# A change to a kernel

A Trainium2 kernel in Tile. Each change is traced through the code before it is run; then its result is given, and at the end why.

## The inputs

From the reference program:

~~~python
kernel_name = 'mk_adj_resnorm_d2_adj_128_e95858'
def setup_inputs(seed: int = 0):
    np.random.seed(seed)
    _w = jnp.asarray
    def _rec_inputs():
        import jax
        import jax.numpy as jnp
        _gk = jax.random.key(seed)
        x = -0.000929 + 1 * jax.random.normal(jax.random.fold_in(_gk, 1), (3327, 128), jnp.float32)
        _w = (1.0 + jnp.arange(3327, dtype=jnp.float32)) ** -0.5
        _w = _w / _w.mean()
        _pij = jnp.clip(0.00480914 * _w[:, None] * _w[None, :], 0.0, 1.0)
        _a = jax.random.uniform(jax.random.fold_in(_gk, 2), (3327, 3327)) < _pij
        _a = jnp.logical_or(_a, jnp.eye(3327, dtype=bool))
        _af = _a.astype(jnp.float32)
        adj = _af
        return x, adj
    x, adj = _rec_inputs()
    def _L0_gnn_setup():
        import jax, jax.numpy as jnp
        import numpy as np
        N = 8192
        D = 128
        EDGE_P = 0.005
        key = jax.random.key(seed)
        kx, ka, kb = jax.random.split(key, 3)
        x = jax.random.normal(kx, (N, D), dtype=jnp.float32)
        adj = (jax.random.uniform(ka, (N, N)) < EDGE_P).astype(jnp.float32)
        adj = jnp.maximum(adj, jnp.eye(N, dtype=jnp.float32))
        beta = jax.random.uniform(kb, (1,), dtype=jnp.float32)
        return {'x': x, 'adj': adj, 'beta': beta}
    _L0_gnn_all = _L0_gnn_setup()
    _L0_gnn_in = {k: v for k, v in _L0_gnn_all.items() if k in ('beta', )}
    del _L0_gnn_all
    def _L1_gnn_setup():
        import jax, jax.numpy as jnp
        import numpy as np
        N = 1024
        D = 128
        H = 8
        key = jax.random.key(seed)
        ks = jax.random.split(key, 7)
        s = (D * H) ** (-0.5)
        return {'x': jax.random.normal(ks[0], (N, D), dtype=jnp.float32), 'spatial_encoding': jax.random.normal(ks[1], (N, N), dtype=jnp.float32), 'edge_encoding': jax.random.normal(ks[2], (N, N), dtype=jnp.float32), 'Wq': jax.random.normal(ks[3], (D * H, D), dtype=jnp.float32) * s, 'Wk': jax.random.normal(ks[4], (D * H, D), dtype=jnp.float32) * s, 'Wv': jax.random.normal(ks[5], (D * H, D), dtype=jnp.float32) * s, 'Wo': jax.random.normal(ks[6], (D, D * H), dtype=jnp.float32) * s}
    _L1_gnn_all = _L1_gnn_setup()
    _L1_gnn_in = {k: v for k, v in _L1_gnn_all.items() if k in ('Wq', 'Wk', 'Wv', 'Wo', )}
    del _L1_gnn_all
    return {
        "x": x,
        "adj": adj,
        "L0_gnn_beta": _L0_gnn_in["beta"],
        "L1_gnn_Wq": _L1_gnn_in["Wq"],
        "L1_gnn_Wk": _L1_gnn_in["Wk"],
        "L1_gnn_Wv": _L1_gnn_in["Wv"],
        "L1_gnn_Wo": _L1_gnn_in["Wo"],
    }
~~~

## The kernel

This version passes the check below. Parts that the changes do not touch are left out, as marked.

~~~python
from contextlib import ExitStack
import concourse.bass as bass
import concourse.tile as tile
from concourse import mybir
from concourse.bass import ds
from concourse.masks import make_identity
from concourse._compat import with_exitstack
F32 = mybir.dt.float32
F32R = mybir.dt.float32r
BF16 = mybir.dt.bfloat16
AF = mybir.ActivationFunctionType
ALU = mybir.AluOpType
AX = mybir.AxisListType
PSUM = bass.MemoryType.PSUM
DRAM = bass.MemoryType.DRAM
P = 128
N = 3327
T = 26
NP = P * T
D = 128
H = 8
# ... lines 22 to 31 stand in the diff
PAD = -1.0e20
BIG = 3.0e38
EPS = 1e-5
FULL = ((0, 112), (112, P - 1))
@with_exitstack
def gnn_two_layers(
    ctx: ExitStack,
    tc: tile.TileContext,
    x: bass.AP,
    adj: bass.AP,
    beta: bass.AP,
    wqT: bass.AP,
    wkT: bass.AP,
    wvT: bass.AP,
    woT: bass.AP,
    out: bass.AP,
):
    nc = tc.nc
    const = ctx.enter_context(tc.tile_pool(name="const", bufs=1))
    dram = ctx.enter_context(tc.tile_pool(name="dram", bufs=1, space=DRAM))
    small = ctx.enter_context(tc.tile_pool(name="small", bufs=4))
    ident = const.tile([P, P], F32, name="ident")
    make_identity(nc, ident)
    two = const.tile([P, P], BF16, name="two")
    nc.vector.tensor_scalar_mul(two, ident, 2.0)
    real = const.tile([P, 1], F32, name="real")
    nc.vector.tensor_scalar(real, ident[:, P - 1 : P], -1.0, 1.0, op0=ALU.mult, op1=ALU.add)
    x1 = const.tile([P, T, D], F32, name="x1")
    q_s = dram.tile([NP, C], F32, name="q_s")
    k_s = dram.tile([NP, C], F32, name="k_s")
    v_s = dram.tile([NP, C], F32, name="v_s")
# ... lines 63 to 68 stand in the diff
            tensor=a.tensor,
            offset=a.offset + (first * T + t) * width,
            ap=[[T * width, parts], [1, width]],
        )
    def node_parts():
        return [(slice(a, b), T * D) for a, b in FULL] + [(slice(P - 1, P), (T - 1) * D)]
    def node_blocks(a: bass.AP, part: slice, width: int):
        return bass.AP(
            tensor=a.tensor,
            offset=a.offset + part.start * T * D,
            ap=[[T * D, part.stop - part.start], [1, width]],
        )
    def heads(a: bass.AP):
        return bass.AP(
            tensor=a.tensor,
            offset=a.offset,
            ap=[[HG * N * H, NG], [T * H, P], [N * H, HG], [1, T * H]],
        )
    def load_adj(adj_raw, adj_prm, t: int):
        raw = adj_raw.tile([P, NP], F32, name="raw")
        nc.gpsimd.memset(raw[:, N:NP], PAD)
        if t < T - 1:
            nc.sync.dma_start(raw[:, :N], node_rows(adj, t, N))
        else:
            for a, b in FULL:
                nc.sync.dma_start(raw[a:b, :N], node_rows(adj, t, N, b - a, a))
            nc.sync.dma_start(raw[P - 1 : P, :N], node_rows(adj, t - 1, N, 1, P - 1))
        prm = adj_prm.tile([P, NP], F32, name="prm")
        nc.gpsimd.tensor_copy(
            prm.rearrange("p (t k) -> p t k", t=T), raw.rearrange("p (k t) -> p t k", t=T)
        )
        return prm
    def layernorm(dst: bass.AP, src: bass.AP):
        stats = small.tile([P, T, nc.vector.BN_STATS_DIM], F32, name="ln_stats", bufs=1)
        mv = small.tile([P, T, nc.vector.BN_AGGR_DIM], F32, name="ln_mv", bufs=1)
        rstd = small.tile([P, T], F32, name="ln_rstd", bufs=1)
        for t in range(T):
            nc.vector.bn_stats(stats[:, t, :], src[:, t, :])
            nc.vector.bn_aggr(mv[:, t, :], stats[:, t, :])
        nc.vector.tensor_scalar(rstd, mv[:, :, 1], EPS, None, op0=ALU.add)
        nc.scalar.activation(rstd, rstd, AF.Sqrt)
        nc.vector.reciprocal(rstd, rstd)
        for t in range(T):
            nc.vector.tensor_scalar(
                dst[:, t, :],
                src[:, t, :],
                mv[:, t, 0:1],
                rstd[:, t : t + 1],
                op0=ALU.subtract,
                op1=ALU.mult,
            )
    def copy(i: int, dst: bass.AP, src: bass.AP):
        if i % 2:
            nc.scalar.copy(dst, src)
        else:
            nc.vector.tensor_copy(dst, src)
    def transpose_nodes(ps: tile.TilePool, dst: bass.AP, block):
        for c in range(0, T, 4):
            n = min(4, T - c)
            tp = ps.tile([P, 4 * P], F32, name="tp")
            for i in range(n):
                nc.tensor.transpose(tp[:, i * P : (i + 1) * P], block(c + i), ident)
            copy(c // 4, dst[:, c * P : (c + n) * P], tp[:, : n * P])
    def score_piece(ps, lhsT, rhs, j):
        sc = ps.tile([P, 2, 512], F32, name="sc")
        for i in range(2):
            c = j * PC + i * W
            nc.tensor.matmul(sc[:, i, :W], lhsT, rhs[:, c : c + W], start=True, stop=True)
        return sc[:, :, :W]
    def piece(a: bass.AP, j: int):
        return a[:, j * PC : (j + 1) * PC].rearrange("p (a b) -> p a b", a=2)
    def weighted(ps, pool, acc, s, value, c):
        n = min(4, T - 4 * c)
        tp = ps.tile([P, 4 * P], F32, name="tp")
        for i in range(n):
            t = 4 * c + i
            nc.tensor.transpose(tp[:, i * P : (i + 1) * P], s[:, t * P : (t + 1) * P], ident)
        pt = pool.tile([P, 4 * P], F32, name="pt")
        copy(c, pt[:, : n * P], tp[:, : n * P])
        for i in range(n):
            t = 4 * c + i
            nc.tensor.matmul(
                acc, pt[:, i * P : (i + 1) * P], value(t), start=(t == 0), stop=(t == T - 1)
            )
    NCH = (T + 3) // 4
    with ExitStack() as l0:
        big = l0.enter_context(tc.tile_pool(name="l0_big", bufs=1))
        adj_raw = l0.enter_context(tc.tile_pool(name="adj_raw", bufs=1))
        adj_prm = l0.enter_context(tc.tile_pool(name="adj_prm", bufs=2))
        adj_tp = l0.enter_context(tc.tile_pool(name="adj_tp", bufs=1))
        work = l0.enter_context(tc.tile_pool(name="l0_work", bufs=2))
        ptp = l0.enter_context(tc.tile_pool(name="l0_pt", bufs=3))
        ps_sc = l0.enter_context(tc.tile_pool(name="l0_sc", bufs=2, space=PSUM))
        ps_tp = l0.enter_context(tc.tile_pool(name="l0_tp", bufs=2, space=PSUM))
        ps_av = l0.enter_context(tc.tile_pool(name="l0_av", bufs=2, space=PSUM))
# ... lines 164 to 166 left out
        for part, width in node_parts():
            nc.sync.dma_start(xf[part, :width], node_blocks(x, part, width))
        beta_t = const.tile([P, 1], F32, name="beta_t")
        nc.sync.dma_start(beta_t, bass.AP(tensor=beta.tensor, offset=beta.offset, ap=[[0, P], [1, 1]]))
        ones = const.tile([P, P], F32, name="ones")
        nc.gpsimd.memset(ones, 1.0)
        prm_next = load_adj(adj_raw, adj_prm, 0)
        xT = big.tile([P, NP], F32, name="xT")
        transpose_nodes(ps_tp, xT, lambda t: xs[:, t, :])
        sq = work.tile([P, NP], F32, name="s")
        nc.vector.tensor_mul(sq, xf, xf)
        norm_q = const.tile([P, T], F32, name="norm_q")
        nc.vector.reduce_sum(norm_q, sq.rearrange("p (t d) -> p t d", t=T), axis=AX.X)
        nc.scalar.activation(norm_q, norm_q, AF.Sqrt)
        sqT = work.tile([P, NP], F32, name="s")
        nc.vector.tensor_mul(sqT, xT, xT)
        norm_k = big.tile([P, NP], F32, name="norm_k")
        for j in range(NPC):
            nc.scalar.activation(piece(norm_k, j), score_piece(ps_sc, ones, sqT, j), AF.Sqrt)
        hid = big.tile([P, T, D], F32, name="hid")
        def turn_adj(t: int, prm):
            b, i = divmod(t, QT)
            if i == 0:
                turn_adj.aT = adj_tp.tile([P, T, QT * P], BF16, name="aT")
            aT = turn_adj.aT
            for c in range(0, T, 4):
                n = min(4, T - c)
                tp = ps_tp.tile([P, 4 * P], F32, name="tp")
                for k in range(n):
                    nc.tensor.transpose(
                        tp[:, k * P : (k + 1) * P], prm[:, (c + k) * P : (c + k + 1) * P], ident
                    )
                nc.scalar.copy(
                    aT[:, c : c + n, i * P : (i + 1) * P],
                    tp[:, : n * P].rearrange("p (k q) -> p k q", k=n),
                )
            if i == QT - 1:
                nc.sync.dma_start(aT_s[b], aT)
            elif t == T - 1:
                w = (i + 1) * P
                nc.sync.dma_start(aT_s[b][:, :, :w], aT[:, :, :w])
        def scores0(t: int):
            prm = prm_next
            turn_adj(t, prm)
            s = work.tile([P, NP], F32, name="s")
            mn = small.tile([P, NPC], F32, name="mn")
            rec = work.tile([P, NP], F32, name="rec")
            nc.gpsimd.tensor_scalar(
                rec, norm_k, norm_q[:, t : t + 1], 1e-7, op0=ALU.mult, op1=ALU.add
            )
            nc.vector.reciprocal(rec, rec)
            nc.gpsimd.tensor_scalar(prm, prm, -1.0, 1.0e9, op0=ALU.add, op1=ALU.mult)
            for j in range(NPC):
                sc = score_piece(ps_sc, xT[:, t * P : (t + 1) * P], xT, j)
                nc.vector.scalar_tensor_tensor(
                    piece(s, j), sc, beta_t, piece(rec, j), op0=ALU.mult, op1=ALU.mult
                )
                nc.vector.tensor_tensor_reduce(
                    out=piece(s, j),
                    in0=piece(s, j),
                    in1=piece(prm, j),
                    scale=-1.0,
                    scalar=BIG if j == 0 else mn[:, j - 1 : j],
                    op0=ALU.add,
                    op1=ALU.min,
                    accum_out=mn[:, j : j + 1],
                )
            den = small.tile([P, 1], F32, name="den0")
            nc.scalar.activation(s, s, AF.Exp, bias=mn[:, NPC - 1 : NPC], scale=-1.0, accum_out=den)
            return s, den
        def values0(t: int, s, den):
            acc = ps_av.tile([P, D], F32, name="av0")
            for c in range(NCH):
                weighted(ps_tp, ptp, acc, s, lambda k: xs[:, k, :], c)
            rden = small.tile([P, 1], F32, name="rden0")
            nc.vector.reciprocal(rden, den)
            nc.vector.scalar_tensor_tensor(
                hid[:, t, :], acc, rden, xs[:, t, :], op0=ALU.mult, op1=ALU.add
            )
        pending = None
        for t in range(T):
            got = scores0(t)
            if t + 1 < T:
                prm_next = load_adj(adj_raw, adj_prm, t + 1)
            if pending is not None:
                values0(t - 1, *pending)
            pending = got
        values0(T - 1, *pending)
        layernorm(x1, hid)
    with ExitStack() as pr:
        big = pr.enter_context(tc.tile_pool(name="pr_big", bufs=1))
        work = pr.enter_context(tc.tile_pool(name="pr_work", bufs=2))
        ps = pr.enter_context(tc.tile_pool(name="pr_ps", bufs=3, space=PSUM))
        ps_tp = pr.enter_context(tc.tile_pool(name="pr_tp", bufs=2, space=PSUM))
        ws = []
        for name, w in (("wq", wqT), ("wk", wkT), ("wv", wvT)):
            wt = big.tile([P, C], F32, name=name)
            nc.sync.dma_start(wt, w)
            ws.append(wt)
        x1T = big.tile([P, NP], F32, name="x1T")
        transpose_nodes(ps_tp, x1T, lambda t: x1[:, t, :])
        for t in range(T):
            for n, (wt, dst) in enumerate(zip(ws, (q_s, k_s, v_s))):
                pq = ps.tile([P, 2, 512], F32, name="pq")
                for i in range(2):
                    nc.tensor.matmul(
                        pq[:, i, :],
                        x1T[:, t * P : (t + 1) * P],
                        wt[:, i * 512 : (i + 1) * 512],
                        start=True,
                        stop=True,
                    )
                row = work.tile([P, C], F32, name="row")
                flat = pq.rearrange("p a b -> p (a b)")
                if n == 0:
                    nc.vector.tensor_scalar_mul(row, flat, float(D) ** -0.5)
                else:
                    copy(n, row, flat)
                nc.sync.dma_start(node_rows(dst, t, C), row)
        for g in range(NG):
            for src, dst in ((k_s, kp_s), (q_s, qp_s)):
                nat = work.tile([P, HG, T * H], F32, name="nat")
                nc.sync.dma_start(nat, heads(src)[g])
                by_t = work.tile([P, T, P], F32, name="by_t")
                nc.gpsimd.tensor_copy(
                    by_t.rearrange("p t (g h) -> p g t h", h=H),
                    nat.rearrange("p g (t h) -> p g t h", h=H),
                )
                turned = work.tile([P, NP], F32, name="turned")
                transpose_nodes(ps_tp, turned, lambda t: by_t[:, t, :])
                nc.vector.tensor_copy(turned[:, NP - 1 : NP], turned[:, NP - 1 - P : NP - P])
                high = work.tile([P, NP], F32R, name="high", bufs=1)
                nc.vector.tensor_copy(high, turned)
                low = work.tile([P, NP], F32R, name="low", bufs=1)
# ... lines 301 to 507 stand in the diff
            if u.b < NB - 1:
                nc.sync.dma_start(dst, src)
            else:
                for a, b in FULL:
                    nc.sync.dma_start(dst[a:b], src[a:b, :, : u.nt * H])
# ... lines 513 to 562 stand in the diff
        ps = fi.enter_context(tc.tile_pool(name="fi_ps", bufs=2, space=PSUM))
        ps_tp = fi.enter_context(tc.tile_pool(name="fi_tp", bufs=2, space=PSUM))
        wo = big.tile([P, H, D], F32, name="wo")
        nc.sync.dma_start(wo, woT.rearrange("(m p) c -> p m c", p=P))
        hid = big.tile([P, T, D], F32, name="hid1")
        for t in range(T):
            row = work.tile([P, C], F32, name="orow")
            if t < T - 1:
                nc.sync.dma_start(row, node_rows(o_s, t, C))
            else:
                for a, b in FULL:
                    nc.sync.dma_start(row[a:b], node_rows(o_s, t, C, b - a, a))
                nc.sync.dma_start(row[P - 1 : P], node_rows(o_s, t - 1, C, 1, P - 1))
            oT = work.tile([P, H, P], F32, name="oT")
            for half_i in range(2):
                tp = ps_tp.tile([P, 4, P], F32, name="otp")
                for i in range(4):
                    m = 4 * half_i + i
                    nc.tensor.transpose(tp[:, i, :], row[:, m * P : (m + 1) * P], ident)
                copy(half_i, oT[:, 4 * half_i : 4 * half_i + 4, :], tp)
            pp = ps.tile([P, D], F32, name="pp")
            for m in range(H):
                nc.tensor.matmul(pp, oT[:, m, :], wo[:, m, :], start=(m == 0), stop=(m == H - 1))
            nc.vector.tensor_add(hid[:, t, :], pp, x1[:, t, :])
        res = big.tile([P, T, D], F32, name="res")
        layernorm(res, hid)
        rf = res.rearrange("p t d -> p (t d)")
        for part, width in node_parts():
            nc.sync.dma_start(node_blocks(out, part, width), rf[part, :width])
_OUT = ((N, D), "float32")
def kernel(x, adj, L0_gnn_beta, L1_gnn_Wq, L1_gnn_Wk, L1_gnn_Wv, L1_gnn_Wo):
    import numpy as np
    import concourse.bacc as bacc
    from concourse.bass_utils import run_bass_kernel_spmd
    given = {
        "x": x,
        "adj": adj,
        "beta": L0_gnn_beta,
        "wqT": np.asarray(L1_gnn_Wq).T,
        "wkT": np.asarray(L1_gnn_Wk).T,
        "wvT": np.asarray(L1_gnn_Wv).T,
        "woT": np.asarray(L1_gnn_Wo).T,
    }
    nc = bacc.Bacc("TRN2", target_bir_lowering=False, num_devices=1)
    arrays, args = {}, []
    for name, a in given.items():
        a = np.ascontiguousarray(a)
        arrays[f"in_{name}_dram"] = a
        args.append(
            nc.dram_tensor(
                f"in_{name}_dram", a.shape, mybir.dt.from_np(a.dtype), kind="ExternalInput"
            ).ap()
        )
    shape, dtype = _OUT
    args.append(
        nc.dram_tensor("out_0_dram", shape, mybir.dt.from_np(np.dtype(dtype)), kind="ExternalOutput").ap()
    )
    with tile.TileContext(nc) as tc:
        gnn_two_layers(tc, *args)
    r = run_bass_kernel_spmd(nc, [arrays], core_ids=[0])
    return r.results[0]["out_0_dram"]
~~~

## The check

Each version is built for the chip and then run in the instruction-level simulator with its race detector on. The run must end, and the outputs must be finite and agree with the reference within bounds. A version can fail by a data race, a semaphore race, a deadlock, NaN or inf, wrong values, a read of memory that it has not written, or a refusal by the build. The simulator fills memory that was never written with NaN and refuses most reads of bytes that still belong to an earlier tile. Tile gives a tile its slot at its first write; tiles of one tag take their slots in the order in which the code first writes them, while other ready work may be reordered; a deadlock over slots is found when the kernel is built. The race detector takes semaphore waits and drains, with what follows from them, as order. Queue order serves between TensorE's matmuls and transposes, except in the row-tile case below; on another engine it does not order a compute instruction's write after an earlier compute instruction's read, whatever the distance. It also counts as data races, when nothing orders them, two engines on one PSUM bank and 32-partition quadrant, reads included; two matmuls from different row tiles of one tiling mode into one bank and quadrant; and two Pool instructions in which different Q7 cores both read or both write the same 16 partitions, the cores being counted from each operand's start partition. A wait on an engine's compute instruction covers its earlier compute instructions. Most reads of SBUF or PSUM bytes last written under another tensor's name are refused, padding included.

## Change 1, to the kernel above

~~~diff
--- before.py
+++ after.py
@@ -22,10 +22,10 @@
 C = D * H
 HG = P // H
 NG = D // HG
-QT = 4
+QT = 3
 NB = (T + QT - 1) // QT
 G4 = D // 4
-KR = 4 * H + 2
+KR = 4 * H
 W = 416
 PC = 2 * W
 NPC = NP // PC
@@ -63,6 +63,7 @@
     o_s = dram.tile([NP, C], F32, name="o_s")
     qp_s = dram.tile([D, 2, H, NP], F32, name="qp_s")
     kp_s = dram.tile([D, 2, H, NP], F32, name="kp_s")
+    vt_s = dram.tile([G4, P, 4, T, H + 1], F32, name="vt_s")
     aT_s = dram.tile([NB, P, T, QT * P], BF16, name="aT_s")
     def node_rows(a: bass.AP, t: int, width: int, parts: int = P, first: int = 0):
         return bass.AP(
@@ -301,207 +302,234 @@
                 nc.gpsimd.tensor_tensor(low, turned, high.bitcast(F32), ALU.subtract)
                 for i, part in enumerate((high, low)):
                     nc.sync.dma_start(dst[g * HG : (g + 1) * HG, i], part.bitcast(F32))
-    o_h = heads(o_s)
-    v_h = bass.AP(
-        tensor=v_s.tensor,
-        offset=v_s.offset,
-        ap=[[4 * N * H, G4], [T * H, P], [N * H, 4], [1, T * H]],
-    )
+        for g in range(NG):
+            nat = work.tile([P, HG, T * H], F32, name="nat")
+            nc.sync.dma_start(nat, heads(v_s)[g])
+            vals = work.tile([P, HG, T, H + 1], F32, name="vals")
+            nc.gpsimd.memset(vals[:, :, :, H : H + 1], 1.0)
+            nc.gpsimd.tensor_copy(
+                vals[:, :, :, :H], nat.rearrange("p g (t h) -> p g t h", h=H)
+            )
+            nc.vector.tensor_scalar_mul(vals[:, :, T - 1], vals[:, :, T - 1], real)
+            nc.sync.dma_start(
+                vt_s[4 * g : 4 * g + 4].rearrange("a p h t f -> p a (h t f)"),
+                vals.rearrange("p (a h) t f -> p a (h t f)", a=4),
+            )
     with ExitStack() as at:
         fix = at.enter_context(tc.tile_pool(name="at_fix", bufs=1))
-        adp = at.enter_context(tc.tile_pool(name="at_adj", bufs=2))
-        pp = at.enter_context(tc.tile_pool(name="at_p", bufs=10))
+        keys = at.enter_context(tc.tile_pool(name="at_k", bufs=3))
+        pp = at.enter_context(tc.tile_pool(name="at_p", bufs=4))
         sm = at.enter_context(tc.tile_pool(name="at_sm", bufs=2))
-        ps_e = at.enter_context(tc.tile_pool(name="at_e", bufs=3, space=PSUM))
-        ps_m = at.enter_context(tc.tile_pool(name="at_m", bufs=2, space=PSUM))
+        ps_e = at.enter_context(tc.tile_pool(name="at_e", bufs=2, space=PSUM))
+        ps_m = at.enter_context(tc.tile_pool(name="at_m", bufs=1, space=PSUM))
         ps_o = at.enter_context(tc.tile_pool(name="at_o", bufs=1, space=PSUM))
-        NK, NV = 3, 3
-        kxs, vts = [], []
-        for i in range(NK):
-            kx = fix.tile([P, 2, NP], F32R, name=f"kx{i}")
-            for s in range(2):
-                for a in range(2):
-                    r = slice(64 * a + 32, 64 * a + 34)
-                    nc.vector.memset(kx[r, s].bitcast(F32), 1.0)
-            kxs.append(kx)
-        for i in range(NV):
-            vt = fix.tile([P, 4, T, H + 1], F32, name=f"vt{i}")
-            nc.gpsimd.memset(vt[:, :, :, H : H + 1], 1.0)
-            nc.gpsimd.tensor_scalar(
-                vt[:, :, T - 1, H], vt[:, :, T - 1, H], real, 1.0, op0=ALU.mult, op1=ALU.mult
-            )
-            vts.append(vt)
+        QB = QT * P
+        AHEAD, LAG = 3, 2
         acc = ps_o.tile([P, 512], F32, name="acc")
         nc.vector.memset(acc, 0.0)
+        one = fix.tile([P, P], F32R, name="one")
+        nc.vector.tensor_copy(one, ones)
+        parts = []
+        for i in range(2):
+            two_parts = fix.tile([P, QT, 4, 32], F32R, name=f"parts{i}")
+            nc.vector.memset(two_parts.bitcast(F32), 0.0)
+            parts.append(two_parts)
+        aT = fix.tile([P, T, QB], BF16, name="aT1")
+        eT = fix.tile([P, T, QB], F32, name="eT1")
         units = [(b, g) for b in range(NB) for g in range(G4)]
-        adj_of = {}
-        def load_block(b):
-            n = min(QT, T - b * QT) * P
-            aT = adp.tile([P, T, QT * P], BF16, name="aT1")
-            nc.sync.dma_start(aT[:, :, :n], aT_s[b][:, :, :n])
-            adj_of[b] = aT
+        NU = len(units)
+        def width(b):
+            return min(QT, T - b * QT) * P
+        def load_adj_tile(b, j):
+            w = width(b)
+            nc.sync.dma_start(aT[:, j, :w], aT_s[b][:, j, :w])
+        def exp_adj_tile(b, j):
+            w = width(b)
+            nc.scalar.activation(eT[:, j, :w], aT[:, j, :w], AF.Exp, scale=2.0)
         class Unit:
             pass
         def load_unit(i):
             b, g = units[i]
             u = Unit()
             u.i, u.b, u.g = i, b, g
-            u.nt = min(QT, T - b * QT)
-            u.nq = u.nt * P
-            u.kx, u.vt = kxs[i % NK], vts[i % NV]
-            u.qx = sm.tile([P, 2, QT * P], F32R, name="qx", bufs=3)
-            for s in range(2):
-                for a in range(2):
-                    h = 4 * g + 2 * s + a
+            u.nq = width(b)
+            u.nt = u.nq // P
+            u.kx = keys.tile([P, NP], F32R, name="kx")
+            u.qx = keys.tile([P, QB], F32R, name="qx")
+            for a in range(4):
+                h = 4 * g + a
+                for r in range(2):
+                    nc.sync.dma_start(
+                        u.kx[32 * a + 16 * r : 32 * a + 16 * r + 16].bitcast(F32),
+                        kp_s[h].rearrange("c f n -> (c f) n"),
+                    )
+                for c in range(2):
+                    src = qp_s[h, c][:, b * QB : b * QB + u.nq]
                     for r in range(2):
-                        nc.sync.dma_start(
-                            u.kx[64 * a + 16 * r : 64 * a + 16 * r + 16, s].bitcast(F32),
-                            kp_s[h].rearrange("c f n -> (c f) n"),
-                        )
-                    for c in range(2):
-                        src = qp_s[h, c][:, b * QT * P : b * QT * P + u.nq]
-                        for r in range(2):
-                            p0 = 64 * a + 16 * c + 8 * r
-                            nc.sync.dma_start(u.qx[p0 : p0 + 8, s, : u.nq].bitcast(F32), src)
-            for a in range(2):
-                r = slice(64 * a + 32, 64 * a + 34)
-                nc.gpsimd.memset(u.qx[r].bitcast(F32), 0.0)
-            vn = sm.tile([P, 4, T * H], F32, name="vn")
-            nc.sync.dma_start(vn, v_h[g])
-            v4 = vn.rearrange("p h (t f) -> p h t f", f=H)
-            nc.gpsimd.tensor_copy(u.vt[:, :, : T - 1, :H], v4[:, :, : T - 1])
-            nc.gpsimd.tensor_scalar(
-                u.vt[:, :, T - 1, :H], v4[:, :, T - 1], real, 1.0, op0=ALU.mult, op1=ALU.mult
-            )
-            u.mx = sm.tile([P, 2, QT, 2, 7], F32, name="mx")
+                        p0 = 32 * a + 16 * c + 8 * r
+                        nc.sync.dma_start(u.qx[p0 : p0 + 8, : u.nq].bitcast(F32), src)
+            u.vt = keys.tile([P, 4, T, H + 1], F32, name="vt")
+            nc.sync.dma_start(u.vt, vt_s[g])
+            u.mx = sm.tile([P, 4, QT, 7], F32, name="mx")
+            u.cx = sm.tile([P, QB], F32R, name="cx")
             return u
         def rows(a):
-            return slice(64 * a, 64 * a + KR)
-        def max_tiles(u):
-            out = []
-            for s in range(2):
-                for q in range(u.nt):
-                    for c in range(6):
-                        out.append((s, q, c))
-                for q in range(0, u.nt, 2):
-                    out.append((s, q, 6))
-            return out
-        def max_tile(u, s, q, c):
-            m = ps_m.tile([P, 2, 512], F32, name="m")
+            return slice(32 * a, 32 * a + KR)
+        def max_steps(u):
+            pairs = [((2, 3), (q,), c) for q in range(u.nt) for c in range(6)]
+            single = [((a,), (q,), c) for q in range(u.nt) for c in range(6) for a in range(2)]
+            pairs.append(((2, 3), (0, 1), 6))
+            single += [((a,), (0, 1), 6) for a in range(2)]
+            if u.nt == 3:
+                for k in range(6):
+                    q, c = (k % 3, k // 3)
+                    pairs.insert(3 * k + 2, ((0, 1), (q,), c))
+                    single = [x for x in single if x[1:] != ((q,), c)]
+                pairs.append(((0, 1, 2, 3), (2,), 6))
+            out = [[] for _ in range(T)]
+            for k, x in enumerate(pairs):
+                out[k * T // len(pairs)].append(x)
+            assert len(single) == T, len(single)
+            return [(p, x) for p, x in zip(out, single)]
+        def max_product(u, dst, a, q, c):
+            k0, k1 = (c * 512, c * 512 + 512) if c < 6 else (3072, NP)
+            nc.tensor.matmul(
+                dst,
+                u.qx[rows(a), q * P : (q + 1) * P],
+                u.kx[rows(a), k0:k1],
+                start=True,
+                stop=True,
+            )
+        def max_pair(u, hs, qs, c):
+            m = ps_m.tile([P, 2, 512], F32, name="m2")
             if c < 6:
+                for i, a in enumerate(hs):
+                    max_product(u, m[:, i], a, qs[0], c)
+                def rest():
+                    nc.vector.tensor_reduce(
+                        u.mx[:, hs[0] : hs[1] + 1, qs[0], c], m, axis=AX.X, op=ALU.max
+                    )
+            elif len(hs) == 2:
+                for i, q in enumerate(qs):
+                    for k, a in enumerate(hs):
+                        max_product(u, m[:, k, i * 256 : (i + 1) * 256], a, q, c)
+                def rest():
+                    nc.vector.tensor_reduce(
+                        u.mx[:, hs[0] : hs[1] + 1, qs[0] : qs[1] + 1, c],
+                        m.rearrange("p a (q k) -> p a q k", q=2),
+                        axis=AX.X,
+                        op=ALU.max,
+                    )
+            else:
                 for a in range(2):
-                    nc.tensor.matmul(
-                        m[:, a, :],
-                        u.qx[rows(a), s, q * P : (q + 1) * P],
-                        u.kx[rows(a), s, c * 512 : (c + 1) * 512],
-                        start=True,
-                        stop=True,
-                    )
-                nc.vector.tensor_reduce(u.mx[:, s, q, :, c], m, axis=AX.X, op=ALU.max)
+                    max_product(u, m[:, a, :256], a, qs[0], c)
+                def rest():
+                    for a in range(2):
+                        max_product(u, m[:, a, 256:], 2 + a, qs[0], c)
+                    nc.vector.tensor_reduce(
+                        u.mx[:, :, qs[0], c].rearrange("p (x a) -> p a x", a=2),
+                        m.rearrange("p a (x k) -> p a x k", x=2),
+                        axis=AX.X,
+                        op=ALU.max,
+                    )
+            return rest
+        def max_single(u, hs, qs, c):
+            m = ps_m.tile([P, 512], F32, name="m1")
+            a = hs[0]
+            if c < 6:
+                max_product(u, m, a, qs[0], c)
+                nc.vector.tensor_reduce(u.mx[:, a, qs[0], c : c + 1], m, axis=AX.X, op=ALU.max)
             else:
-                for i in range(2):
-                    for a in range(2):
-                        nc.tensor.matmul(
-                            m[:, a, i * 256 : (i + 1) * 256],
-                            u.qx[rows(a), s, (q + i) * P : (q + i + 1) * P],
-                            u.kx[rows(a), s, 3072:],
-                            start=True,
-                            stop=True,
-                        )
+                for i, q in enumerate(qs):
+                    max_product(u, m[:, i * 256 : (i + 1) * 256], a, q, c)
                 nc.vector.tensor_reduce(
-                    u.mx[:, s, q : q + 2, :, c].rearrange("p q a -> p a q"),
-                    m.rearrange("p a (q k) -> p a q k", q=2),
+                    u.mx[:, a, qs[0] : qs[1] + 1, c],
+                    m.rearrange("p (q k) -> p q k", q=2),
                     axis=AX.X,
                     op=ALU.max,
                 )
-        def shift(u):
-            neg = sm.tile([P, 2, QT, 2], F32, name="neg")
+        def shift_parts(u):
+            neg = sm.tile([P, 4, QT], F32, name="neg")
             nc.vector.tensor_reduce(
                 neg[:, :, : u.nt], u.mx[:, :, : u.nt], axis=AX.X, op=ALU.max, negate=True
             )
-            two_parts = sm.tile([P, 2, 2, 2, QT], F32R, name="two_parts")
-            by_q = neg.rearrange("p s q a -> p s a q")
-            for s in range(2):
-                nc.vector.tensor_copy(two_parts[:, s, 0, :, : u.nt], by_q[:, s, :, : u.nt])
-                nc.vector.tensor_tensor(
-                    two_parts[:, s, 1, :, : u.nt],
-                    by_q[:, s, :, : u.nt],
-                    two_parts[:, s, 0, :, : u.nt].bitcast(F32),
-                    ALU.subtract,
-                )
-            tp = ps_m.tile([P, 2, 512], F32, name="m")
-            nc.tensor.transpose(
-                tp[:32, 0, :P], two_parts.rearrange("p s c a q -> p (s c a q)").bitcast(F32), ident
-            )
-            sb = sm.tile([32, P], F32R, name="sb")
-            nc.scalar.copy(sb, tp[:32, 0, :P])
-            for s in range(2):
-                for c in range(2):
-                    for a in range(2):
-                        r0 = ((s * 2 + c) * 2 + a) * QT
-                        p0 = 64 * a + 32 + c
-                        nc.sync.dma_start(
-                            u.qx[p0 : p0 + 1, s, : u.nq]
-                            .bitcast(F32)
-                            .rearrange("o (q n) -> o q n", q=u.nt),
-                            sb[r0 : r0 + u.nt].bitcast(F32),
-                        )
-        def exp_pair(u, j, s):
-            es = []
-            for a in range(2):
-                e = ps_e.tile([P, 512], F32, name="e")
+            t = parts[u.i % 2].rearrange("p q h x -> p h q x")
+            nc.vector.tensor_copy(t[:, :, : u.nt, 0], neg[:, :, : u.nt])
+            nc.vector.tensor_tensor(
+                t[:, :, : u.nt, 1], neg[:, :, : u.nt], t[:, :, : u.nt, 0].bitcast(F32), ALU.subtract
+            )
+        def shift_rows(u):
+            tp = ps_e.tile([P, 2, 512], F32, name="e")
+            for q in range(u.nt):
+                nc.tensor.transpose(
+                    tp[:, 0, q * P : (q + 1) * P],
+                    parts[u.i % 2][:, q].rearrange("p h x -> p (h x)").bitcast(F32),
+                    ident,
+                )
+            nc.scalar.copy(u.cx[:, : u.nq], tp[:, 0, : u.nq])
+        def add_adj(u, j):
+            e = ps_e.tile([P, 2, 512], F32, name="e")
+            for i in range(2):
+                for c in range(4):
+                    r = slice(32 * c, 32 * c + 32)
+                    nc.tensor.matmul(
+                        e[r, i, : u.nq],
+                        two[:, r],
+                        aT[:, j, : u.nq],
+                        start=True,
+                        stop=False,
+                        tile_position=(0, 32 * c),
+                    )
+            return e
+        def scores(u, j, e, hs, start):
+            for i, a in enumerate(hs):
                 nc.tensor.matmul(
-                    e[:, : u.nq], two, adj_of[u.b][:, j, : u.nq], start=True, stop=False
-                )
-                es.append(e)
-            for a in range(2):
-                nc.tensor.matmul(
-                    es[a][:, : u.nq],
-                    u.kx[rows(a), s, j * P : (j + 1) * P],
-                    u.qx[rows(a), s, : u.nq],
-                    start=False,
-                    stop=True,
-                )
-            out = []
-            for a in range(2):
-                pt = pp.tile([P, 512], F32, name="pt")
-                nc.scalar.activation(pt[:, : u.nq], es[a][:, : u.nq], AF.Exp)
-                out.append(pt)
-            return out
+                    e[:, i, : u.nq],
+                    u.kx[rows(a), j * P : (j + 1) * P],
+                    u.qx[rows(a), : u.nq],
+                    start=start,
+                    stop=False,
+                )
+        def shifts(u, e, hs):
+            for i, a in enumerate(hs):
+                r = slice(32 * a, 32 * a + 2)
+                nc.tensor.matmul(e[:, i, : u.nq], one[r], u.cx[r, : u.nq], start=False, stop=True)
+        def exps(u, e, name):
+            pt = pp.tile([P, 2, QB], F32, name=name)
+            nc.scalar.activation(pt[:, :, : u.nq], e[:, :, : u.nq], AF.Exp)
+            return pt
         def weigh(u, j, pts):
-            for h, pt in enumerate(pts):
+            for h in range(4):
                 nc.tensor.matmul(
                     acc[32 * h : 32 * h + H + 1, : u.nq],
                     u.vt[:, h, j],
-                    pt[:, : u.nq],
+                    pts[h // 2][:, h % 2, : u.nq],
                     start=(j == 0),
                     stop=(j == T - 1),
                     tile_position=(0, 32 * h),
                 )
         def take(u):
-            u.ot = sm.tile([P, 512], F32, name="ot")
+            u.ot = sm.tile([P, QB], F32, name="ot")
             nc.scalar.copy(u.ot[:, : u.nq], acc[:, : u.nq])
         def finish(u):
-            tp = ps_m.tile([P, 2, 512], F32, name="m")
+            tp = ps_m.tile([P, 512], F32, name="m1")
             for q in range(u.nt):
                 nc.tensor.transpose(
-                    tp[:, 0, q * P : (q + 1) * P], u.ot[:, q * P : (q + 1) * P], ident
-                )
-            by = tp[:, 0, : u.nq].rearrange("p (q h r) -> p h q r", q=u.nt, h=4)
+                    tp[:, q * P : (q + 1) * P], u.ot[:, q * P : (q + 1) * P], ident
+                )
+            by = tp[:, : u.nq].rearrange("p (q h r) -> p h q r", q=u.nt, h=4)
             rden = sm.tile([P, 4, QT], F32, name="rden")
             nc.vector.reciprocal(rden[:, :, : u.nt], by[:, :, :, H])
             ob = sm.tile([P, 4, QT, H], F32, name="ob")
-            for h in range(4):
-                nc.vector.tensor_tensor(
-                    ob[:, h, : u.nt],
-                    by[:, h, :, :H],
-                    rden[:, h, : u.nt].unsqueeze(2).to_broadcast([P, u.nt, H]),
-                    ALU.mult,
-                )
-            c0 = u.b * QT * H
+            nc.vector.tensor_tensor(
+                ob[:, :, : u.nt],
+                by[:, :, :, :H],
+                rden[:, :, : u.nt].unsqueeze(3).to_broadcast([P, 4, u.nt, H]),
+                ALU.mult,
+            )
             dst = bass.AP(
                 tensor=o_s.tensor,
-                offset=o_s.offset + 4 * u.g * N * H + c0,
+                offset=o_s.offset + 4 * u.g * N * H + u.b * QT * H,
                 ap=[[T * H, P], [N * H, 4], [1, u.nt * H]],
             )
             src = ob.rearrange("p h q f -> p h (q f)")
@@ -513,50 +541,97 @@
                 w = (u.nt - 1) * H
                 nc.sync.dma_start(dst[P - 1 : P, :, :w], src[P - 1 : P, :, :w])
         with tc.manual_schedule(
-            engines={mybir.EngineType.PE, mybir.EngineType.Activation, mybir.EngineType.DVE}
+            engines={
+                mybir.EngineType.PE,
+                mybir.EngineType.Activation,
+                mybir.EngineType.DVE,
+                mybir.EngineType.Pool,
+            }
         ):
-            load_block(0)
-            nxt = load_unit(0)
-            for m in max_tiles(nxt):
-                max_tile(nxt, *m)
-            shift(nxt)
-            todo = None
+            us = {0: load_unit(0), 1: load_unit(1)}
+            steps = {}
+            def max_step(k):
+                i, j = divmod(k, T)
+                if i >= NU:
+                    return None
+                if j == 0:
+                    steps[i] = max_steps(us[i])
+                return us[i], steps[i][j]
+            def max_now(k):
+                got = max_step(k)
+                if got is None:
+                    return
+                u, (pairs, single) = got
+                for p in pairs:
+                    max_pair(u, *p)()
+                max_single(u, *single)
+            for j in range(T):
+                load_adj_tile(0, j)
+            for k in range(T):
+                max_now(k)
+            shift_parts(us[0])
+            shift_rows(us[0])
+            for k in range(T, T + AHEAD):
+                max_now(k)
+            for j in range(T):
+                exp_adj_tile(0, j)
+            e_a = add_adj(us[0], 0)
+            todo = []
+            turn = []
             done = None
-            for i in range(len(units)):
-                u = nxt
-                nxt = None
-                ms = []
-                if i + 1 < len(units):
-                    if units[i + 1][0] not in adj_of:
-                        load_block(units[i + 1][0])
-                    nxt = load_unit(i + 1)
-                    ms = max_tiles(nxt)
-                given, LAST = 0, 2 * (T - 2)
-                def some(k):
-                    nonlocal given
-                    want = -(-len(ms) * min(k + 1, LAST) // LAST)
-                    while given < want:
-                        max_tile(nxt, *ms[given])
-                        given += 1
-                for j in range(T):
-                    pts = exp_pair(u, j, 0)
-                    some(2 * j)
-                    if todo is not None:
-                        weigh(*todo)
-                        if todo[1] == T - 1:
-                            take(todo[0])
-                            done = todo[0]
-                    pts = pts + exp_pair(u, j, 1)
-                    some(2 * j + 1)
-                    if j == 2 and done is not None:
+            for s in range(NU * T + LAG):
+                i, j = divmod(s, T)
+                u = us.get(i)
+                if u is not None:
+                    if j == 2 and i + 2 < NU:
+                        us[i + 2] = load_unit(i + 2)
+                    got = max_step(s + T + AHEAD)
+                    rests = []
+                    v = single = None
+                    scores(u, j, e_a, (0, 1), False)
+                    if got is not None:
+                        v, (pairs, single) = got
+                        rests = [max_pair(v, *p) for p in pairs]
+                    shifts(u, e_a, (0, 1))
+                    pt_a = exps(u, e_a, "pa")
+                    e_b = ps_e.tile([P, 2, 512], F32, name="e")
+                    scores(u, j, e_b, (2, 3), True)
+                    for rest in rests:
+                        rest()
+                    if single is not None:
+                        max_single(v, *single)
+                    shifts(u, e_b, (2, 3))
+                    pt_b = exps(u, e_b, "pb")
+                    nc.gpsimd.tensor_tensor(
+                        pt_b[:, :, : u.nq],
+                        pt_b[:, :, : u.nq],
+                        eT[:, j, : u.nq].unsqueeze(1).to_broadcast([P, 2, u.nq]),
+                        ALU.mult,
+                    )
+                    todo.append((u, j, (pt_a, pt_b)))
+                    if v is not None and (s + T + AHEAD) % T == T - 1:
+                        shift_parts(v)
+                    if j == T - 2 and i + 1 < NU:
+                        shift_rows(us[i + 1])
+                    if j == 5 and done is not None:
                         finish(done)
                         done = None
-                    if j == T - 2 and nxt is not None:
-                        shift(nxt)
-                    todo = (u, j, pts)
-            weigh(*todo)
-            take(todo[0])
-            finish(todo[0])
+                if s >= LAG:
+                    w = todo.pop(0)
+                    weigh(*w)
+                    if w[1] == T - 1:
+                        take(w[0])
+                        done = w[0]
+                        us.pop(w[0].i)
+                i1, j1 = divmod(s + 1, T)
+                if i1 < NU:
+                    e_a = add_adj(us[i1], j1)
+                if turn and turn[0][0] <= s:
+                    exp_adj_tile(*turn.pop(0)[1:])
+                if u is not None and i + 1 < NU and units[i + 1][0] != u.b:
+                    load_adj_tile(u.b + 1, j)
+                    turn.append((s + 5, u.b + 1, j))
+            finish(done)
     with ExitStack() as fi:
         big = fi.enter_context(tc.tile_pool(name="fi_big", bufs=1))
         work = fi.enter_context(tc.tile_pool(name="fi_work", bufs=3))
~~~

### Trace

1. Hunks in order.
- Constants: `QT` 4 to 3, so `NB` = 9 and block 8 has 2 tiles; `KR` 34 to 32.
- New DRAM tile `vt_s` [32, 128, 4, 26, 9].
- Projection phase: a loop builds `vals` (new tag in `pr_work`, bufs 2) and stores `vt_s`.
- Attention pools: `keys` bufs 3, `pp` bufs 4, `ps_e` bufs 2 with two-bank tiles, `ps_m` bufs 1 with tags `m2` and `m1`; new `one`, `parts`, single `aT`, `eT`.
- `load_unit`: four heads at partitions 32a; `vt` by DMA; new `cx`.
- `max_steps`, `max_pair`, `max_single` replace `max_tiles`.
- `shift_parts`, `shift_rows`, `add_adj`, `scores`, `shifts`, `exps` replace `shift` and `exp_pair`; `finish` uses `m1`.
- The manual schedule adds Pool; new main loop with `AHEAD, LAG = 3, 2`.

2. PSUM. `e` 2 banks × 2 = 4, `m2` 2, `m1` 1, `acc` 1. Total 8 of 8 banks, so it fits.

3. SBUF, projection phase, bytes per partition. `const`: ident 512, two 256, ones 512, x1 13312, small items, about 15 KiB. `pr_big`: 3 × 4096 + 13312 = 25600. `pr_work`: row 8192, nat 26624, by_t 26624, turned 26624, high and low 26624, vals 16·26·9·4 = 14976 × 2 = 29952; sum 144640. Total about 186 KiB of about 208. Attention: aT 19968, eT 39936, keys 3 × (13312 + 1536 + 3744) = 55776, pp 2 × 4 × 3072 = 24576, parts 3072, sm under 10 KiB; about 165 KiB with `const`. Both fit.

4. `vals`. The memset writes column 8 and the copy writes columns 0 to 7, so every byte is written before the multiply by `real`. The destination `p a (h t f)` merges contiguous dims of `vt_s`, and head 16g + 4a + h lands in group 4g + a. The indices match `u.vt[:, h, j]`.

5. `max_steps` for nt = 3. Pairs 18 + 1 = 19; singles 36 + 2 = 38. The loop moves (q, c) for c = 0, 1 and q = 0, 1, 2 into six pairs on heads (0, 1) and drops 12 singles: 26, the assert holds. Pairs become 19 + 6 + 1 = 26, so `k * T // 26` = k, one per step. The four-head pair is appended last, at step 25. For nt = 2: singles 24 + 2 = 26; pairs 13 at steps 0, 2, …, 24. Every (head, q, c) of `u.mx` with q < nt is written once.

6. Four-head pair: does it put two row tiles into one bank? `max_product(u, m[:, a, :256], a, ...)` writes bank 0 from head 0 (partitions 0–31, row tile 0) and bank 1 from head 1. `rest()` then issues `max_product(u, m[:, a, 256:], 2 + a, ...)`: bank 0 from partitions 64–95 and bank 1 from 96–127. All have K = 32 and 128 output partitions, so the same tiling mode, different row tiles, one bank and all quadrants. The Trainium skill, page "PSUM — Partial Sum Buffer", states that different row tiles cannot access one bank at the same time, that software must synchronise them, and that disjoint columns do not help.

7. What orders them? In the prologue `max_now` runs `max_pair(u, *p)()`, so for k = 25 (unit 0, block 0, nt = 3) TensorE sees four matmuls in a row: head 0 bank 0, head 1 bank 1, head 2 bank 0, head 3 bank 1. No other engine touches `m` between them; the `tensor_reduce` comes after. The operands `u.qx` and `u.kx` of heads 2 and 3 were awaited at earlier steps, and those waits are on DMAs, not on TensorE completion. The first matmul may wait for DVE to release the `m2` slot, but that precedes both writes. No printed line makes the third matmul wait on the first; only queue order links them, and the check excludes that across row tiles. This is a conflict on every schedule. In the main loop other matmuls stand between the halves, which is still only queue order.

8. `scores` against `shifts`. `scores` writes `e[:, i]` from `rows(a)`; `shifts` writes it from `slice(32 * a, 32 * a + 2)`, the same row tile a. Heads of a pair use banks i = 0, 1. Each bank sees one row tile per `e` tile. `add_adj` uses K = 128 with column tiles, another tiling mode. Reuse of an `e` slot passes through the ScalarE read in `exps` or in `shift_rows`, which waits on TensorE.

9. `m1` reuse. Singles alternate heads 0 and 1 in one bank, but each new tile waits for the DVE reduce of the previous one, which waited on its matmul. That chain is a semaphore order.

10. Written bits. `add_adj` sets `start=True` per quadrant of each bank, clearing only its own quadrant; `scores` and `shifts` then accumulate. In `m2` each `start=True, stop=True` product clears bits only, and the data of the other half stays readable.

11. Slots. `e` order: `shift_rows` tile, then e_a, e_b alternating; at j = 24 `tp` takes the slot of e_a, freed by `exps`, and the next e_a takes that of e_b. `pa`, `pb`: step s writes while s−2 and s−1 are live, 3 of 4. `keys`: unit i + 2 loads at j = 2, and `weigh` for (i−1, 25) runs at j = 1, so the slot is free. `mx` of unit i + 1 is finished at j = 22, where `shift_parts(v)` reads it; unit i + 2 starts at j = 23. `cx` has two live tiles, bufs 2. `ot` is taken at j = 1 and finished at j = 5. No cycle shows.

12. Block turn. `load_adj_tile(u.b + 1, j)` follows the last `add_adj` on tile j; tile 0 is loaded long before `add_adj` at s + 1 needs it. `eT[j]` is rewritten five steps after its last Pool read; for j = 25 at step 4 of the next unit, needed at step 25. `aT_s[8]` holds w = 256 columns (divmod(25, 3) = (8, 1)), and `width(8)` = 256.

13. First writes. `parts` is zeroed, `cx` is written on 128 partitions and read on two rows per head, `acc` is zeroed before `take` reads all partitions. `one` reads `ones`, which lives in `const`. `add_adj` gives `tile_position=(0, 32 * c)` for outputs starting at partition 32c, which matches. Whether the builder accepts float32r operands at partition 96 is not shown, and the Trainium skill does not say.

14. Weighing. Space, counts, slots and first writes close. The fault of steps 6 and 7 lies in printed lines, occurs in the prologue at k = 25 and needs no special timing. A build refusal over step 13 is only possible. The forecast is a PSUM bank conflict between row tiles 0 and 2 (and 1 and 3) in `m2`, reported as a data race.

Verdict before the run: it fails with a data race (chance of passing: 24 in 100).

### Result

The version failed with a data race.

~~~text
PsumBankConflict: PSUM bank conflict (core 0): PE WRITE(m2_5912) and the earlier PE WRITE(m2_5912) both use PSUM bank 4, partitions 0-31, and nothing orders them: the earlier instruction is PE instruction #2947 and engine PE is only synchronized with PE instructions through #2944. PSUM collision: two Tensor Engine matmuls from different row tiles (stationary operands at SBUF partitions 0 and 64, tiling mode 32x128) write the same PSUM bank quadrant (partitions 0-127 and 0-127) without ordering. The PE array runs different row tiles of one tiling mode concurrently; on trn2 this is NRT error 1004 (PSUM_COLLISION) at 4 or more fp32 columns per matmul and silently wrong sums at 1-2 columns.
Prior Instruction I-5913 :  PE Matmult wait:S[DVE_49]>=692 out=[dt.float32@m2_5912_set:[[1024, 128], [1, 256]]] in=[dt.float32r@kx_5648_set+3072:[[3328, 32], [1, 256]], dt.float32r@qx_5649_set+256:[[384, 32], [1, 128]]] start_tensor_calc=True stop_tensor_calc=True tile_size=(32, 128) tile_position=(0, 0) 
Current Instruction I-5915 :  PE Matmult out=[dt.float32@m2_5912_set+256:[[1024, 128], [1, 256]]] in=[dt.float32r@kx_5648_set+216064:[[3328, 32], [1, 256]], dt.float32r@qx_5649_set+24832:[[384, 32], [1, 128]]] start_tensor_calc=True stop_tensor_calc=True tile_size=(32, 128) tile_position=(64, 0) 
~~~

## Trying a fix

Steps 6 and 7 found it. In `m2_5912`, I-5913 is head 0 at tile position (0, 0) and I-5915 is head 2 at (64, 0), both in bank 4 at columns 0 and 256; TensorE is synchronized only through #2944, before #2947. `rest()` in the main loop needs the same order. A DVE read between the halves supplies it.

~~~diff
--- before.py
+++ after.py
@@ -424,12 +424,13 @@
                 for a in range(2):
                     max_product(u, m[:, a, :256], a, qs[0], c)
+                nc.vector.tensor_reduce(
+                    u.mx[:, 0:2, qs[0], c], m[:, :, :256], axis=AX.X, op=ALU.max
+                )
                 def rest():
+                    m_hi = ps_m.tile([P, 2, 512], F32, name="m2")
                     for a in range(2):
-                        max_product(u, m[:, a, 256:], 2 + a, qs[0], c)
+                        max_product(u, m_hi[:, a, :256], 2 + a, qs[0], c)
                     nc.vector.tensor_reduce(
-                        u.mx[:, :, qs[0], c].rearrange("p (x a) -> p a x", a=2),
-                        m.rearrange("p a (x k) -> p a x k", x=2),
-                        axis=AX.X,
-                        op=ALU.max,
+                        u.mx[:, 2:4, qs[0], c], m_hi[:, :, :256], axis=AX.X, op=ALU.max
                     )
             return rest
~~~

The second `m2` tile takes the only slot after the first tile's reduce, and that reduce waits for heads 0 and 1, so heads 2 and 3 are ordered after them. The reduce precedes the new tile in code order, so no slot cycle arises. PSUM stays at 8 banks, the pair list at 26, and only written columns are read. The main loop had not yet run, so a later race or wrong value could still be hidden there; a pass is more likely. Chance of passing: 77 in 100.

The patched version passed the check.

The pass confirms that, with heads 0 and 1 reduced before a fresh `m2` tile takes heads 2 and 3, the check finds no bank conflict; the patched version was not run on a chip. The patch cures the fault in both callers of `max_pair`. It gives up one four-head reduce and lets TensorE wait for a reduce between the two halves. The unpatched main loop was never reached, so its own conflict is unproven.

## Why change 1 failed

The deciding rule is in the message and in the Trainium skill, page "PSUM — Partial Sum Buffer": different row tiles may not use one bank at once, and software must order them. That page measured error 1004 at 4 or more fp32 columns; these write 256, so a chip would be expected to raise it when they overlap (not run). Before the change `max_tile` gave each head its own bank `m[:, a]`.

The trace in hindsight. Steps 6 and 7 decided it and hold: they named the pair, the prologue step k = 25 and the missing order. Step 3 has a slip: 15 KiB plus 25600 and 144640 bytes is about 181 KiB, not 186 KiB, and it still fits.

Step 13 left float32r operands at partition 96 open; the build accepted the kernel, so that doubt is settled. Step 7's remark on the main loop was not tested by itself, since the failing check stopped in the prologue. The code that steps 8 to 12 cleared is kept in the patched version, which passed in the simulator.

To carry over. When matmuls that use only part of the array's rows share a PSUM bank, list for each bank and quadrant the start partitions of the operands that write it. Two matmuls from different row tiles of one tiling mode into one bank and quadrant need semaphore waits or a drain to order them; disjoint columns and queue order do not serve.
